# Transformer block: compressed rotary attention, then a top-2 routed expert feed-forward

A Trainium2 kernel in raw Bass, and a series of changes to it. Each change is traced through the code, then its result is given.

The kernel runs `NB` = 16 batches of `S` = 256 tokens through attention in a software pipeline, in which each engine's `step(b, s)` works on several neighbouring batches, on PE and the scalar and vector engines at quarter and head positions (q, g). PE accumulates into PSUM banks such as `pa` and `pb`, the scalar and vector engines empty them, and Pool normalises and scatters each token's row to two expert regions of `dispatched`. Unused rows behind each expert's last token are filled from `padt`. After that, 88 tiles of 128 rows pass through transpose, first layer, Gelu, second layer and a scatter into `results`, with `tin` and `yo` in eight slots and PSUM tiles used in pairs. Every order between engines and DMAs comes from explicit semaphore counts.

## The inputs

The reference program's inputs, by name, type and shape:

~~~text
L0_attn_x: float32 [16, 256, 128]
L0_attn_Wd_q_w: float32 [128, 64]
L0_attn_Wd_q_b: float32 [64]
L0_attn_Wu_q_w: float32 [64, 128]
L0_attn_Wu_q_b: float32 [128]
L0_attn_Wq_r_w: float32 [64, 128]
L0_attn_Wq_r_b: float32 [128]
L0_attn_Wk_r_w: float32 [128, 128]
L0_attn_Wk_r_b: float32 [128]
L0_attn_Wd_kv_w: float32 [128, 64]
L0_attn_Wd_kv_b: float32 [64]
L0_attn_Wu_k_w: float32 [64, 128]
L0_attn_Wu_k_b: float32 [128]
L0_attn_Wu_v_w: float32 [64, 128]
L0_attn_Wu_v_b: float32 [128]
L0_attn_Wo_w: float32 [128, 128]
L0_attn_Wo_b: float32 [128]
L0_ffn_gate_w: float32 [128, 24]
L0_ffn_gate_b: float32 [24]
L0_ffn_w1: float32 [24, 128, 512]
L0_ffn_b1: float32 [24, 512]
L0_ffn_w2: float32 [24, 512, 128]
L0_ffn_b2: float32 [24, 128]
~~~

## The kernel

This version passes the check below. Parts that the changes do not touch are left out, as marked.

~~~python
from contextlib import ExitStack
import numpy as np
import concourse.bass as bass
from concourse import mybir
F32 = mybir.dt.float32
BF16 = mybir.dt.bfloat16
U32 = mybir.dt.uint32
I32 = mybir.dt.int32
ALU = mybir.AluOpType
ACT = mybir.ActivationFunctionType
AX = mybir.AxisListType
P = 128
NB, S, D = 16, 256, 128
H, HD = 16, 8
DQ = 64
NE, DF, TOPK = 24, 512, 2
FC = DF // P
QT = S // P
T = NB * S
NT = T // P
NG = 4
NQ = H // NG
NP = 3
QW = NG * HD
KR = NP * NP * HD
SCALE = float(H + 2 * DQ) ** -0.5
EPS = 1e-5
REG = T + P
ROWW = D + 4
TILES = (TOPK * T + NE * (P - 1)) // P
UNROLL, SLOTS = 8, 8
TILES = -(-TILES // UNROLL) * UNROLL
CHUNK = 4
PADR = 1 + QT
PLAN = 13
C_ID, C_TRI, C_ONE = 0, P, 2 * P
C_COS = 3 * P
C_SIN = C_COS + 2 * S
C_EXP = C_SIN + 2 * S
C_BASE = C_EXP + NE
C_PART = C_BASE + NE
C_PAD = C_PART + 1
NCONST = C_PAD + 1
W_D = 0
W_U = W_D + P
W_KR = W_U + 5 * P
W_O = W_KR + 2 * P
W_G = W_O + P
W_B1 = W_G + NE
W_B = W_B1 + NE * FC
NW = W_B + 7
R_V, R_O, R_G = 0, P, 2 * P
NR = R_G + NE
# ... lines 54 to 81 left out
def build(nc, x_in, w_in, r_in, b2_in, w1_in, w2_in, c_in, rows_in, out):
    with ExitStack() as ctx:
        def sb(name, shape, dt=F32):
            return ctx.enter_context(nc.sbuf_tensor(name, shape, dt))
        def ps(name, shape):
            return ctx.enter_context(nc.psum_tensor(name, shape, F32))
        def sem(name):
            return ctx.enter_context(nc.semaphore(name))
        dispatched = nc.dram_tensor("dispatched", ((NE + 1) * REG, ROWW), F32, kind="Internal").ap()
        parts_out = nc.dram_tensor("parts_out", (2, NP, D * S), BF16, kind="Internal").ap()
        results = nc.dram_tensor("results", (TOPK * T, D), F32, kind="Internal").ap()
# ... lines 93 to 146 left out
        pos = sb("pos", [P, QT * TOPK], U32)
        count = sb("count", [P, 3, NE])
        counti = sb("counti", [P, NE], I32)
        past = sb("past", [P, 2, NE])
        place_ = sb("place_", [P, 4])
        table = sb("table", [1, 2, P], I32)
        ends = sb("ends", [1, NE], I32)
        padt = qkp[:, :, :, :].rearrange("p z i s -> p (z i s)")[:, 0:2 * PADR * ROWW].bitcast(F32).rearrange("p (k w) -> p k w", k=PADR)
        warm = sb("warm", [P, 1])
        gates = sb("gates", [P, NT, TOPK])
        gtmp = sb("gtmp", [P, 2, NT])
        tin = [sb(f"tin{i}", [P, ROWW]) for i in range(SLOTS)]
        ridx = [sb(f"ridx{i}", [P, 1], U32) for i in range(SLOTS)]
# ... lines 160 to 173 left out
        lead_banks = [pa, *(bank[:, :, :].rearrange("p t s -> p (t s)") for bank in s2)]
        def own_columns(i, first):
            v = vm[i][:, :, :, :]
            return bass.AP(tensor=v.tensor, offset=v.offset + first,
# ... lines 178 to 180 left out
        IN_USE = 2 * H * S // DF
        SPREAD = 16 * (NP + 1)
# ... lines 183 to 198 left out
        v_full, vst_done, v_done = sem("v_full"), sem("vst_done"), sem("v_done")
        wo_full, x2_done, ln2_st, rstd2_st, xn2_done = sem("wo_full"), sem("x2_done"), sem("ln2_st"), sem("rstd2_st"), sem("xn2_done")
        centred, twin_done, xc_done = sem("centred"), sem("twin_done"), sem("xc_done")
        x2T_full, x2T_done, gate_full, sc_done = sem("x2T_full"), sem("x2T_done"), sem("gate_full"), sem("sc_done")
        top_st, chosen_done, rank_full, rank_done = sem("top_st"), sem("chosen_done"), sem("rank_full"), sem("rank_done")
        pos_st, idx_done, sent = sem("pos_st"), sem("idx_done"), sem("sent")
        plan_st, table_full, table_done, pads_out, ends_done = sem("plan_st"), sem("table_full"), sem("table_done"), sem("pads_out"), sem("ends_done")
        gate_st, gexp_done = sem("gate_st"), sem("gexp_done")
        tile_in = [sem(f"tile_in{i}") for i in range(SLOTS)]
        tile_out = [sem(f"tile_out{i}") for i in range(SLOTS)]
        tT_full, tT_done, ridx_done, w1_done = sem("tT_full"), sem("tT_done"), sem("ridx_done"), sem("w1_done")
        h_full, gelu_done, y_full, y_done = sem("h_full"), sem("gelu_done"), sem("y_full"), sem("y_done")
        back = [sem(f"back{i}") for i in range(NT // CHUNK)]
        weighed, summed, stored = sem("weighed"), sem("summed"), sem("stored")
        final = [sem(f"final{i}") for i in range(2)]
        def wait(eng, s, value):
            if isinstance(value, int) and value <= 0:
                return
            eng.wait_ge(s, value)
        def known_count(eng, value):
            return value if isinstance(value, int) else eng.compute_val(value)
        def wait_apart(eng, s, value):
            if isinstance(value, int):
                wait(eng, s, value)
                return
            value = known_count(eng, value)
            eng.wait_ge(ld_c, 16)
            eng.wait_ge(s, value)
        def pipeline(eng, step):
            step(0, 0)
            step(1, 1)
            with eng.Fori(0, (NB - 6) // 2) as i:
                for odd in range(2):
                    step(i * 2 + (2 + odd), odd)
            for b in range(NB - 4, NB + 2):
                step(b, b % 2)
        def tile_pipeline(eng, step):
            turns = TILES // UNROLL
            for k in range(UNROLL):
# ... lines 238 to 246 left out
        class Tile:
            def __init__(self, turn, k, ahead):
# ... lines 249 to 251 left out
                self.real = not isinstance(self.n, int) or 0 <= self.n < TILES
        def expert_of(eng, tile):
            return eng.value_load(table[0:1, 0, bass.ds(tile.n, 1)], min_val=0, max_val=NE - 1)
        class Held:
            def __init__(self, b):
                known = isinstance(b, int)
                self.attend, self.lead, self.project, self.normalise = (not known or b + i < NB for i in range(4))
                self.route, self.send = (not known or 0 <= b - i < NB for i in (1, 2))
        def leading(b, s, q):
            return (b, s, q + 2) if q < 2 else (b + 1, 1 - s, q - 2)
        def turning(b, s, q):
            return (b, s, q + 1) if q < NQ - 1 else (b + 1, 1 - s, 0)
        SP_PADS = NE // 2
        def pad(eng, first, last):
            eng.wait_ge(ends_done, 1)
            with eng.Fori(0, (last - first) // 4) as i:
                for k in range(4):
                    end = eng.value_load(ends[0:1, bass.ds(i * 4 + (first + k), 1)], min_val=0, max_val=NE * REG - PADR * P)
                    eng.dma_start(dispatched[bass.ds(end, PADR * P), :].rearrange("(p k) w -> p k w", p=P),
                                  padt).then_inc(pads_out, 16)
        block = ctx.enter_context(nc.Block())
        @block.sync
        def _(sp):
            xv = x_in.rearrange("p (t d) -> p t d", t=NT)
            sp.dma_start(x_all[:, 0:2 * QT, :], xv[:, 0:2 * QT, :]).then_inc(ld_x0, 16)
            sp.dma_start(consts[:, 0:C_COS], c_in[:, 0:C_COS]).then_inc(ld_id, 16)
            sp.dma_start(wts[:, 0:W_O], w_in[:, 0:W_O]).then_inc(ld_w, 16)
            sp.dma_start(wts[:, W_O:NW], w_in[:, W_O:NW]).then_inc(ld_w, 16)
            sp.dma_start(consts[:, C_COS:NCONST], c_in[:, C_COS:NCONST]).then_inc(ld_c, 16)
            sp.dma_start(brow[:, :], r_in.partition_broadcast(P)).then_inc(ld_r, 16)
            sp.dma_start(x_all[:, 2 * QT:NT, :], xv[:, 2 * QT:NT, :]).then_inc(ld_x, 16)
            sp.dma_start(rows[:, :, :], rows_in.rearrange("p (t k) -> p t k", t=NT)).then_inc(ld_x, 16)
            w1v = w1_in.rearrange("p (e f) -> p e f", e=NE)
            w2v = w2_in.rearrange("p (e c d) -> p e c d", e=NE, c=FC)
            def store_parts(m):
                done, read = known_count(sp, m + 1), known_count(sp, m * SPREAD)
                wait(sp, part3_done, done)
                wait(sp, spread_in, read)
                sp.dma_start(parts_out.rearrange("z i (p s) -> p (z i) s", s=S),
                             qkp[:, :, :, :].rearrange("p z i s -> p (z i) s")).then_inc(stored_parts, 16)
# ... lines 292 to 306 left out
            def step(b, s):
                held = Held(b)
                for q in range(NQ):
                    if held.lead if q == NQ - 1 else held.attend:
                        add_maxima(*turning(b, s, q))
                    if q == 0 and held.lead and not (isinstance(b, int) and b == 0):
                        spread_rows(b + 1, 1 - s)
                    if q == 1 and held.project and not (isinstance(b, int) and b < 2):
                        e = (b - 2) * (NE // (NB - 4))
                        sp.dma_start(w1[:, bass.ds(e, NE // (NB - 4)), 0:DF], w1v[:, bass.ds(e, NE // (NB - 4)), :]).then_inc(ld_w1, 16)
                    if q == 1 and isinstance(b, int) and b < 2:
                        e = slice(b * NE // 2, (b + 1) * NE // 2)
                        sp.dma_start(w1[:, e, DF:DF + D], b2_in.partition_broadcast(P).rearrange("p (e d) -> p e d", e=NE)[:, e, :]
                                     ).then_inc(ld_b2, 16)
                    if q == 1 and isinstance(b, int) and NB - 4 <= b < NB:
                        n = (NE - IN_USE) // 4
                        e = IN_USE + n * (b - (NB - 4))
                        sp.dma_start(w2[:, e:e + n, :, :], w2v[:, e:e + n, :, :]).then_inc(ld_w2, 16)
                if held.project:
                    store_parts(b + 2)
            sp.wait_ge(neg_st, 2)
            store_parts(0)
            spread_rows(0, 0)
            store_parts(1)
            add_maxima(0, 0, 0)
            spread_rows(1, 1)
            pipeline(sp, step)
            def second_weights(first, last):
                for e in range(first, last, 4):
                    sp.dma_start(w2[:, e:e + 4, :, :], w2v[:, e:e + 4, :, :]).then_inc(ld_w2, 16)
            sp.wait_ge(s2_full, NB * H)
            second_weights(0, IN_USE // 2)
            pad(sp, 0, SP_PADS)
            sp.dma_start(dispatched[NE * REG:NE * REG + P, :], padt[:, 0, :]).then_inc(pads_out, 16)
            second_weights(IN_USE // 2, IN_USE)
            sp.wait_ge(table_done, 1)
            sp.wait_ge(sent, QT * TOPK * 16 * NB)
            def step(turn, k):
                t = Tile(turn, k, 0)
                if not t.real:
                    return
                first = sp.value_load(table[0:1, 1, bass.ds(t.n, 1)], min_val=0, max_val=NE * REG)
                wait(sp, ridx_done, t.n - (SLOTS - 1))
                sp.dma_start(tin[t.slot][:, :], dispatched[bass.ds(first, P), :]).then_inc(tile_in[t.slot], 16)
            tile_pipeline(sp, step)
            for u in range(SLOTS):
                sp.wait_ge(tile_out[u], 16 * (TILES // SLOTS))
            sp.wait_ge(w1_done, TILES)
            rv = results.rearrange("(t p k) d -> p t (k d)", p=P, k=TOPK)
            for c in range(NT // CHUNK):
# ... lines 357 to 363 left out
        def _(pe):
# ... lines 365 to 372 left out
            def turn_max(m, s, j):
                wait(pe, split_done, m * NQ + (j + 1))
                wait(pe, mt_done, m * NQ + j)
                for t in range(QT):
                    mm = nc.tensor.matmul(mturn[:, t * P:(t + 1) * P], mxp[j % 2][:, t, :, :].rearrange("p i g -> p (i g)"),
                                          ident16[:, :], start=True, stop=True)
                mm.then_inc(mt_full, 1)
            def pass2(b, s, h):
                if h % NG == 0:
                    wait(pe, max_in[h // NG], (b + 1) * 16)
                wait(pe, exp_done, b * H + (h - 1))
                for t in range(QT):
                    mm = nc.tensor.matmul(s2[h % 2][:, t, :], krows[s][0:KR + NP, h, t * P:(t + 1) * P],
                                          qrows[s][0:KR + NP, h, :], start=True, stop=True)
                mm.then_inc(s2_full, 1)
            def weigh(b, s, h):
                r, i = divmod(h // 2, NG)
                if h == 0:
                    wait(pe, v_done, b + 1)
                    wait(pe, pv_done, b)
                wait(pe, exp_done, b * H + (h + 2))
                for t in range(QT):
                    for c in range(2):
                        mm = nc.tensor.matmul(pv[2 * QW * c:2 * QW * (c + 1), r, :],
                                              vm[s][:, t, 2 * r + c, 2 * QW * i:2 * QW * (i + 1)],
                                              pr[h // NG % 2][:, h % NG + c, t, :],
                                              start=(i == 0 and t == 0), stop=(i == NG - 1 and t == QT - 1), skip_group_check=True)
                mm.then_inc(pv_full, 2)
            def x_turned(b):
                wait(pe, xn_done, b + 1)
                wait(pe, vst_done, b)
                for t in range(QT):
                    mm = nc.tensor.transpose(pb[:, t * P:(t + 1) * P], xn[:, t, :], ident)
                mm.then_inc(xT_full, 1)
            def compress(b):
                wait(pe, xT_done, b + 1)
                nc.tensor.matmul(pb[:, 0:S], wts[:, W_D:W_D + P], xnT[:, :], start=True, stop=True).then_inc(ct_full, 1)
# ... lines 410 to 422 left out
            def project_out(b):
                wait(pe, norm_st, b + 1)
                wait(pe, rank_done, b + 1)
                for t in range(QT):
                    mm = nc.tensor.matmul(pa[:, t * P:(t + 1) * P], outT[:, t * P:(t + 1) * P],
# ... lines 428 to 434 left out
            def gate(b):
                wait(pe, x2T_done, b + 1)
                for t in range(QT):
                    mm = nc.tensor.matmul(pa[:, t * NE:(t + 1) * NE], xn2T[:, t * P:(t + 1) * P],
                                          wts[:, W_G:W_G + NE], start=True, stop=True)
                mm.then_inc(gate_full, 1)
            def rank(b):
                wait(pe, chosen_done, b + 1)
                w = QT * NE
                nc.tensor.matmul(pa[:, 0:w], tri16[:, :], chosen[:, :, :].rearrange("p t e -> p (t e)"),
                                 start=True, stop=False, skip_group_check=True)
                nc.tensor.matmul(pa[:, NE:w], one16[:, :], chosen[:, 0, :], start=False, stop=False, skip_group_check=True)
                nc.tensor.matmul(pa[:, w:w + NE], one16[:, :], chosen[:, 0, :], start=False, stop=False, skip_group_check=True)
                nc.tensor.matmul(pa[:, w:w + NE], one16[:, :], chosen[:, 1, :], start=False, stop=True,
                                 skip_group_check=True).then_inc(rank_full, 1)
            def step(b, s):
                held = Held(b)
                for h in range(H):
                    q, g = divmod(h, NG)
                    if held.attend if q < 2 else held.lead:
                        m, ms, j = leading(b, s, q)
                        pass1(m, ms, NG * j + g)
                    if held.attend:
                        pass2(b, s, h)
                    if g == 1 and (held.lead if q == NQ - 1 else held.attend):
                        turn_max(*turning(b, s, q))
                    if held.send and (q, g) == (1, 1):
                        rank(b - 2)
                    if held.project and (q, g) == (0, 1):
                        x_turned(b + 2)
                    if g % 2 == 1:
                        if q == 0 and held.route:
                            weigh(b - 1, 1 - s, H - NG + g - 1)
                        elif q > 0 and held.attend:
                            weigh(b, s, h - NG - 1)
                    if held.project:
                        if (q, g) == (0, 2):
                            compress(b + 2)
                        elif (q, g) == (1, 1):
                            wait(pe, ct_done, b + 3)
                            rotary(b + 2, 0, r1_full, pb)
                        elif (q, g) == (2, 0):
                            wait(pe, r1_done, b + 3)
                            rotary(b + 2, 1, r2_full, pb)
                        elif (q, g) == (2, 3):
                            wait(pe, r2_done, b + 3)
                            plain(b + 2, pb)
                        elif (q, g) == (3, 1):
                            wait(pe, qk_done, b + 3)
                            values(b + 2)
                    if held.send:
                        if (q, g) == (0, 0):
                            gate(b - 2)
                    if held.route:
                        if (q, g) == (2, 2):
                            project_out(b - 1)
                        elif (q, g) == (3, 3):
                            x2_turned(b - 1, 1 - s)
            pe.wait_ge(ld_id, 16)
            pe.wait_ge(ld_w, 32)
# ... lines 495 to 513 left out
            pipeline(pe, step)
            pe.wait_ge(plan_st, PLAN)
            pe.wait_ge(rank_done, NB + 1)
            for i in range(2):
                mm = nc.tensor.transpose(pa[0:1, i * P:(i + 1) * P], place_[:, i:i + 1], ident)
            mm.then_inc(table_full, 1)
            pe.wait_ge(table_done, 1)
            pe.wait_ge(ld_w2, 16 * (4 + IN_USE // 4))
            def turn_tile(t):
                wait(pe, tile_in[t.slot], (t.round + 1) * 16)
                nc.tensor.transpose(tps[t.pair][:, 0:P], tin[t.slot][:, 0:D], ident).then_inc(tT_full, 1)
            def hidden(t):
                wait(pe, tT_done, t.n + 1)
                for c in range(FC):
                    mm = nc.tensor.matmul(hps[t.pair][:, :, :].rearrange("p a s -> p (a s)")[:, c * P:(c + 1) * P],
                                          w1s[t.slot % 4][:, c * P:(c + 1) * P], tT[t.pair], start=True, stop=True)
                mm.then_inc(h_full, 1)
            def result(t, e):
                wait(pe, gelu_done, t.n + 1)
                wait(pe, y_done, t.n - 1)
                for c in range(FC):
                    mm = nc.tensor.matmul(yps[t.pair][:, 0, 0:D], hT[t.pair][:, c, :],
                                          w2[:, bass.ds(e, 1), c, :].rearrange("p o d -> p (o d)"), start=(c == 0), stop=(c == FC - 1))
                mm.then_inc(y_full, 1)
            def tile_step(turn, k):
                after, now, before = Tile(turn, k, 1), Tile(turn, k, 0), Tile(turn, k, -1)
                if before.real:
                    e = expert_of(pe, before)
                if after.real:
                    turn_tile(after)
                if now.real:
                    hidden(now)
                if before.real:
                    result(before, e)
# ... lines 548 to 550 left out
        def _(act):
# ... lines 552 to 557 left out
            def take_maxima(m, j):
                wait(act, mt_full, m * NQ + (j + 1))
                if j < 2:
                    wait(act, max_in[j + 2], m * 16)
                else:
                    wait(act, max_in[j - 2], (m + 1) * 16)
                nc.scalar.copy(mrow[j % 2][:, :], mturn).then_inc(mt_done, 1)
            def first_part(b):
                wait(act, qk_done, b + 1)
                wait(act, stored_parts, b * 16)
                nc.scalar.copy(qkp[:, :, 0, :], qk[:, :].rearrange("p (z s) -> p z s", z=2)).then_inc(part1_done, 1)
            def second_part(b):
                wait(act, rest_done, b + 1)
                nc.scalar.copy(qkp[:, :, 1, :], rest[:, :].rearrange("p (z s) -> p z s", z=2)).then_inc(part2_done, 1)
# ... lines 572 to 574 left out
            def take_ct(b):
                wait(act, ct_full, b + 1)
                nc.scalar.activation(ct[:, :], pb[:, 0:S], ACT.Identity, bias=wts[:, W_B:W_B + 1]).then_inc(ct_done, 1)
            def take_weighted(b):
                wait(act, pv_full, (b + 1) * H)
                wait(act, part3_done, min(b + 3, NB) if isinstance(b, int) else b + 3)
                nc.scalar.copy(weighed_sb, pv[:, :, :]).then_inc(pv_done, 1)
            def spread_sums(b):
                wait(act, pv_done, b + 1)
                wait(act, norm_st, b)
                for j in range(NQ):
                    r = QW * (2 * (j % 2) + 1)
                    last = nc.scalar.copy(sums[QW * j:QW * (j + 1), :], weighed_sb[r:r + QW, j // 2, :])
                last.then_inc(sums_done, 1)
            def spread_weighted(b):
                wait(act, wo_full, b)
                for j in range(NQ):
                    r = 2 * QW * (j % 2)
                    last = nc.scalar.copy(outT[QW * j:QW * (j + 1), :], weighed_sb[r:r + QW, j // 2, :])
                last.then_inc(nums_done, 1)
            def take_x2T(b):
                wait(act, x2T_full, b + 1)
                nc.scalar.copy(xn2T[:, :], pa[:, 0:S]).then_inc(x2T_done, 1)
            def step(b, s):
                held = Held(b)
                for h in range(H):
                    q, g = divmod(h, NG)
                    if g == 1 and (held.lead if q == NQ - 1 else held.attend):
                        m, _, j = turning(b, s, q)
                        take_maxima(m, j)
                    if held.attend:
                        exponents(b, h)
                    if held.route and (q, g) == (3, 3) and not (isinstance(b, int) and b == NB):
                        take_x2T(b - 1)
                    if held.project:
                        if (q, g) == (0, 1):
                            wait(act, vst_done, b + 2)
                            take_xT(b + 2)
                        elif (q, g) == (0, 3):
                            take_ct(b + 2)
                        elif (q, g) == (3, 1):
                            first_part(b + 2)
                        elif (q, g) == (3, 2):
                            second_part(b + 2)
                    if held.route:
                        if (q, g) == (0, 3):
                            take_weighted(b - 1)
                            spread_sums(b - 1)
                        elif (q, g) == (1, 2):
                            spread_weighted(b - 1)
# ... lines 625 to 629 left out
                take_xT(m)
                take_ct(m)
                first_part(m)
                second_part(m)
            take_maxima(0, 0)
            pipeline(act, step)
            pad(act, SP_PADS, NE)
            act.wait_ge(gate_st, 1)
            nc.scalar.activation(gtmp[:, 1, :], gtmp[:, 0, :], ACT.Exp).then_inc(gexp_done, 1)
            act.wait_ge(gexp_done, 1)
            nc.scalar.activation(warm[:, :], gtmp[:, 1, 0:1], ACT.Gelu)
            act.wait_ge(table_done, 1)
            def tile_step(turn, k):
                t = Tile(turn, k, 0)
                if not t.real:
                    return
                e = expert_of(act, t)
                wait(act, h_full, t.n + 1)
                for c in range(FC):
                    last = nc.scalar.activation(hT[t.pair][:, c, :], hps[t.pair][:, :, :].rearrange("p a s -> p (a s)")[:, c * P:(c + 1) * P],
                                                ACT.Gelu, bias=wts[:, bass.ds(e * FC + (W_B1 + c), 1)])
                last.then_inc(gelu_done, 1)
            tile_pipeline(act, tile_step)
            act.wait_ge(gate_st, 4)
            for c in range(NT // CHUNK):
                act.wait_ge(back[c], 16)
                for i in range(CHUNK):
                    t = c * CHUNK + i
                    y = chunk(c)[:, i, 1, :]
                    last = nc.scalar.activation(y, y, ACT.Copy, scale=gates[:, t, 1:2])
                last.then_inc(weighed, 1)
        @block.vector
        def _(dve):
# ... lines 663 to 676 left out
            def split_third(m, j):
                xp = mxp[j % 2]
                wait(dve, split_st, (m * NQ + j) * 3 + 3)
                nc.vector.tensor_tensor(xp[:, :, 2, :], mrest[:, :, :], xp[:, :, 1, :], ALU.subtract).then_inc(split_done, 1)
            def split_maxima(m, j):
                split_first(m, j)
                split_second(m, j)
                split_third(m, j)
            def stats_x(first, last):
                for t in range(first, last):
                    nc.vector.bn_stats(st1[:, t, :], x_all[:, t, :]).then_inc(ln1_st, 1)
                dve.wait_ge(ln1_st, first + last)
                for t in range(first, last):
                    nc.vector.bn_aggr(mv1[:, t, :], st1[:, t, :]).then_inc(ln1_st, 1)
            def normalise_x(b):
                dve.wait_ge(rstd1_st, 2 if b < 2 else 4)
                wait(dve, xT_full, b)
                for t in range(QT):
                    last = nc.vector.tensor_scalar(xn[:, t, :], x_all[:, bass.ds(b * QT + t, 1), :].rearrange("p o d -> p (o d)"),
                                                   mv1[:, bass.ds(b * QT + t, 1), 0:1].rearrange("p o d -> p (o d)"),
                                                   rstd1[:, bass.ds(b * QT + t, 1)], ALU.subtract, ALU.mult)
                last.then_inc(xn_done, 1)
            def take_rotary(b, full, turn, col, done, free, bank):
                wait(dve, full, b + 1)
# ... lines 701 to 709 left out
            def leave(b):
                wait(dve, part1_done, b + 1)
                wait(dve, part3_done, b)
                nc.vector.tensor_tensor(rest[:, :].rearrange("p (z s) -> p z s", z=2), qk[:, :].rearrange("p (z s) -> p z s", z=2),
                                        qkp[:, :, 0, :], ALU.subtract).then_inc(rest_done, 1)
            def take_values(b):
                wait(dve, v_full, b + 1)
                wait(dve, v_done, b)
                nc.vector.tensor_tensor(vst[:, :, :], pb[:, 0:S].rearrange("p (t d) -> p t d", t=QT),
                                        brow[:, None, R_V:R_V + P].broadcast_to([P, QT, D]), ALU.add).then_inc(vst_done, 1)
            INV = 4
            def invert_sums(b, t):
                if t == 0:
                    wait(dve, sums_done, b + 1)
                some = sums[:, t * S // INV:(t + 1) * S // INV]
                nc.vector.reciprocal(some, some).then_inc(inv_st, 1)
# ... lines 726 to 729 left out
            def take_out(b):
                wait(dve, wo_full, b + 1)
                wait(dve, xb_done, b + 1)
                xs = x_all[:, bass.ds(b * QT, QT), :]
                nc.vector.tensor_tensor(xs, pa[:, 0:S].rearrange("p (t d) -> p t d", t=QT), xs, ALU.add).then_inc(x2_done, 1)
# ... lines 735 to 742 left out
            TOP = 7
# ... lines 744 to 751 left out
            def best_experts(b):
                wait_apart(dve, top_st, b * TOP + 2)
                for t in range(QT):
                    nc.vector.max_index(arg8[:, t, :], top8[:, t, :], sc[:, t, :]).then_inc(top_st, 1)
                nc.vector.tensor_copy(top_all[:, bass.ds(b * QT, QT), :], top8[:, :, 0:TOPK]).then_inc(top_st, 1)
            def expert_numbers(b):
                wait(dve, top_st, b * TOP + 5)
# ... lines 759 to 768 left out
            POS = 3
            def next_rows(b, s):
                wait(dve, rank_full, b + 1)
                wait(dve, rank_done, b + 1)
                nc.vector.tensor_tensor(rk[s][:, :, :], pa[:, 0:(QT + 1) * NE].rearrange("p (t e) -> p t e", e=NE),
                                        rk[1 - s][:, QT:QT + 1, :].broadcast_to([P, QT + 1, NE]), ALU.add).then_inc(rank_done, 1)
            def choose_rows(b, s):
                wait(dve, rank_done, b + 2)
                nc.vector.tensor_tensor(ohrk[:, :, :].rearrange("p (t k) e -> p t k e", k=TOPK),
                                        oh[:, :, :].rearrange("p (t k) e -> p t k e", k=TOPK),
                                        rk[s][:, 0:QT, None, :].broadcast_to([P, QT, TOPK, NE]), ALU.mult).then_inc(pos_st, 1)
            def sum_rows(b):
                wait(dve, pos_st, b * POS + 1)
                nc.vector.tensor_reduce(posf[:, :], ohrk[:, :, :], AX.X, ALU.add).then_inc(pos_st, 1)
            def place(b):
                wait(dve, pos_st, b * POS + 2)
                nc.vector.tensor_copy(pos[:, :], posf[:, :]).then_inc(pos_st, 1)
            def make_padding():
                dve.wait_ge(stored_parts, NB * 16)
                nc.vector.memset(padt, 0.0).then_inc(pad_st, 1)
                dve.wait_ge(pad_st, 1)
                nc.vector.tensor_copy(padt[:, :, D].bitcast(U32),
                                      consts[:, C_PAD:C_PAD + 1].broadcast_to([P, PADR])).then_inc(pad_st, 1)
            def mark_ends(s):
                dve.wait_ge(pad_st, 2)
                dve.wait_ge(rank_done, NB)
                nc.vector.tensor_copy(ends[:, :], rk[s][0:1, QT, :]).then_inc(ends_done, 1)
            def step(b, s):
                held = Held(b)
                for h in range(H):
                    q, g = divmod(h, NG)
                    straight = isinstance(b, int) and b >= NB
                    if isinstance(b, int) and b == 0 and q < 2 and g == 0:
                        stats_x((10 + 3 * q) * QT, (13 + 3 * q) * QT)
                    if held.project and (q, g) == (3, 2):
                        leave(b + 2)
                    if (q, g) == (3, 0):
                        if held.project:
                            take_qk(b + 2, pb)
                        if held.route:
                            row_means(b - 1)
# ... lines 810 to 815 left out
                    if held.send:
# ... lines 817 to 822 left out
                        elif (q, g) == (0, 3):
                            expert_numbers(b - 2)
                        elif (q, g) == (1, 1):
                            next_rows(b - 2, s)
                            if straight:
                                if b == NB:
                                    mark_ends(s)
                                choose_rows(b - 2, s)
                                sum_rows(b - 2)
                                place(b - 2)
                        elif (q, g) == (1, 2) and not straight:
                            sum_rows(b - 2)
                    if held.project:
                        if (q, g) == (1, 2):
                            take_rotary(b + 2, r1_full, turn1, C_COS, r1_done, True, pb)
                        elif (q, g) == (2, 1):
                            take_rotary(b + 2, r2_full, turn2, C_SIN, r2_done, False, pb)
                        elif (q, g) == (3, 3):
                            take_values(b + 2)
                    if held.route:
                        if (q, g) == (1, 1):
                            invert_sums(b - 1, 0)
                            invert_sums(b - 1, 1)
                        elif (q, g) == (1, 3):
                            invert_sums(b - 1, 2)
                        elif (q, g) == (2, 0):
                            invert_sums(b - 1, 3)
                        elif (q, g) == (2, 3):
                            take_out(b - 1)
                    if leads and g == NG - 1:
                        split_second(m, j)
                    if held.send:
                        if (q, g) == (0, 3):
                            mark(b - 2)
                        elif (q, g) == (1, 1) and not straight:
                            choose_rows(b - 2, s)
                        elif (q, g) == (1, 2) and not straight:
                            place(b - 2)
                    if isinstance(b, int) and b == NB - 1 and (q, g) == (2, 0):
                        make_padding()
                    if leads and g == NG - 1:
                        split_third(m, j)
                    if held.send and (q, g) == (0, 3):
                        mark_tokens(b - 2)
                    if held.route:
                        if (q, g) == (2, 0):
                            normalise_out(b - 1)
                        elif (q, g) == (2, 3):
                            row_stats(b - 1)
                        elif (q, g) == (3, 3) and isinstance(b, int) and b == NB:
                            dve.wait_ge(x2T_full, NB)
                            nc.vector.tensor_copy(xn2T[:, :], pa[:, 0:S]).then_inc(x2T_done, 1)
            links = [0]
            def link(ins):
                links[0] += 1
                ins.then_inc(plan_st, 1)
                dve.wait_ge(plan_st, links[0])
            nc.vector.memset(vm[0][:, :, :, :], 0.0).then_inc(set_v, 1)
            nc.vector.memset(pay[:, :, :, D:ROWW], 0.0).then_inc(set_v, 1)
# ... lines 882 to 889 left out
            nc.vector.tensor_copy(one16[:, :], consts[:, C_ONE:C_ONE + P]).then_inc(set_v, 1)
            nc.vector.tensor_copy(rk[1][:, QT, :], consts[:, C_BASE:C_BASE + NE]).then_inc(rank_done, 1)
            dve.wait_ge(set_v, 4)
            nc.vector.memset(own_columns(1, QW), 1.0).then_inc(set_v, 1)
# ... lines 894 to 926 left out
            after = rk[(NB - 1) % 2][:, QT, :]
            dve.wait_ge(rank_done, NB + 1)
            link(nc.vector.tensor_tensor(count[:, 0, :], after, consts[:, C_BASE:C_BASE + NE], ALU.subtract))
            link(nc.vector.tensor_scalar(counti[:, :], count[:, 0, :], float(P - 1), None, ALU.add))
# ... lines 931 to 942 left out
            assert links[0] == PLAN
            dve.wait_ge(table_full, 1)
            nc.vector.tensor_copy(table[:, :, :].rearrange("p a s -> p (a s)"), pa[0:1, 0:2 * P]).then_inc(table_done, 1)
            nc.vector.tensor_tensor(gtmp[:, 0, :], top_all[:, :, 1], top_all[:, :, 0], ALU.subtract).then_inc(gate_st, 1)
            dve.wait_ge(table_done, 1)
            def take_tile(t):
                wait(dve, tT_full, t.n + 1)
                nc.vector.tensor_copy(tT[t.pair], tps[t.pair][:, 0:P]).then_inc(tT_done, 1)
                wait(dve, tile_out[t.slot], t.round * 16)
                nc.vector.tensor_copy(ridx[t.slot][:, :], tin[t.slot][:, D:D + 1].bitcast(U32)).then_inc(ridx_done, 1)
            def take_weights(t, e):
                wait(dve, y_done, t.n - 3)
                nc.vector.tensor_copy(w1s[t.slot % 4], w1[:, bass.ds(e, 1), :].rearrange("p o f -> p (o f)")).then_inc(w1_done, 1)
            def take_result(t):
                wait(dve, y_full, t.n + 1)
                nc.vector.tensor_tensor(yo[t.slot][:, :], yps[t.pair][:, 0, 0:D], w1s[t.slot % 4][:, DF:DF + D], ALU.add).then_inc(y_done, 1)
            def tile_step(turn, k):
                later, after, before = Tile(turn, k, 2), Tile(turn, k, 1), Tile(turn, k, -1)
                if after.real:
                    take_tile(after)
                if later.real:
                    take_weights(later, expert_of(dve, later))
                if before.real:
                    take_result(before)
            dve.wait_ge(ld_b2, 32)
            dve.wait_ge(ld_w1, 16 * (NB - 4))
            for t in (Tile(0, 0, 0), Tile(0, 0, 1)):
                take_weights(t, expert_of(dve, t))
# ... lines 971 to 979 left out
            for c in range(NT // CHUNK):
# ... lines 981 to 983 left out
                for i in range(CHUNK):
                    t = c * CHUNK + i
                    last = nc.vector.scalar_tensor_tensor(y[:, i, 0, :], y[:, i, 0, :], gates[:, t, 0:1], y[:, i, 1, :],
                                                          ALU.mult, ALU.add)
                last.then_inc(summed, 1)
                if c % 2 == 1:
                    dve.wait_ge(summed, c + 1)
# ... lines 991 to 993 left out
        def _(pool):
# ... lines 995 to 999 left out
            def deviation_rows(b):
                wait(pool, ln2_st, (b + 1) * 2 * QT)
                deviation(mv2[:, :, 1], ve2[:, :], rstd2[:, :], rstd2_st, b * 2)
            def deviation_x(first, last, before):
                pool.wait_ge(ln1_st, 2 * last)
                deviation(mv1[:, first:last, 1], ve1[:, first:last], rstd1[:, first:last], rstd1_st, before)
            def add_out_bias(b):
# ... lines 1007 to 1034 left out
            def normalise_x(b):
                if isinstance(b, int) and b < 5:
                    pool.wait_ge(rstd1_st, 8 if b == 4 else 6)
                wait_apart(pool, xT_full, b)
                nc.gpsimd.tensor_tensor(xn[:, :, :], x_all[:, bass.ds(b * QT, QT), :],
                                        mv1[:, bass.ds(b * QT, QT), 0:1].broadcast_to([P, QT, D]), ALU.subtract).then_inc(xc_done, 1)
                wait_apart(pool, xc_done, b - 2)
                nc.gpsimd.tensor_tensor(xn[:, :, :], xn[:, :, :], rstd1[:, bass.ds(b * QT, QT), None].broadcast_to([P, QT, D]),
# ... lines 1043 to 1047 left out
                                      vst[:, :, :].rearrange("p t (j g d) -> p (t j) g d", j=NQ, g=NG)).then_inc(v_done, 1)
            def send(b, s):
                wait(pool, twin_done, b + 1)
                nc.gpsimd.tensor_copy(pay[:, :, :, D].bitcast(U32),
                                      rows[:, bass.ds(b * QT, QT), :]).then_inc(idx_done, 1)
                wait(pool, idx_done, b + 1)
                if isinstance(b, int) and b == NB - 1:
                    pool.wait_ge(pads_out, 16 * (NE + 1))
                wait_apart(pool, pos_st, (b + 1) * 3)
                for t in range(QT):
                    for k in range(TOPK):
                        n = t * TOPK + k
                        nc.gpsimd.indirect_dma_start(
                            dispatched, bass.IndirectOffsetOnAxis(ap=pos[:, n:n + 1], axis=0),
                            pay[:, t, k, :], None).then_inc(sent, 16)
            def step(b, s):
                held = Held(b)
                if isinstance(b, int) and b == 1:
                    deviation_x(10 * QT, NT, 6)
                if held.project:
                    add_out_bias(b + 2)
                if held.normalise:
                    normalise_x(b + 3)
                if held.lead:
                    give_values(b + 1, 1 - s)
                if held.project:
                    add_biases(b + 2)
                if held.send:
                    send(b - 2, s)
                if held.project:
                    sum_turns(b + 2)
                if held.route:
                    deviation_rows(b - 1)
                    normalise_rows(b - 1)
                if held.project:
                    third_part(b + 2)
                if held.route:
                    twin_rows(b - 1)
# ... lines 1086 to 1111 left out
            def tile_step(turn, k):
                t = Tile(turn, k, -1)
                if not t.real:
                    return
                wait_apart(pool, y_done, t.n + 1)
                nc.gpsimd.indirect_dma_start(results, bass.IndirectOffsetOnAxis(ap=ridx[t.slot][:, 0:1], axis=0),
                                             yo[t.slot][:, :], None, bounds_check=TOPK * T - 1,
                                             oob_is_err=False).then_inc(tile_out[t.slot], 16)
# ... lines 1120 to 1124 left out
def kernel(**inputs):
# ... lines 1126 to 1131 left out
    def col(v):
        return v.reshape(-1, 1)
# ... lines 1134 to 1151 left out
    aps = [nc.dram_tensor("in_" + k, v.shape, mybir.dt.from_np(v.dtype), kind="ExternalInput").ap() for k, v in arrays.items()]
    out = nc.dram_tensor("out", (P, NT * D), F32, kind="ExternalOutput").ap()
# ... lines 1154 to 1158 left out
~~~

## The check

Each version is built for the chip and then run in the instruction-level simulator with its race detector on. The run must end, and the outputs must be finite and agree with the reference within bounds. A version can fail by a data race (a PSUM bank conflict among them), a semaphore race, a deadlock, NaN or inf, wrong values, a read of memory that it has not written, or a refusal by the build. The simulator fills memory that was never written with NaN and refuses most reads of bytes that still belong to an earlier tile.

## Change 1, to the kernel above

~~~diff
--- before.py
+++ after.py
@@ -521,9 +521,12 @@
             pe.wait_ge(ld_w2, 16 * (4 + IN_USE // 4))
             def turn_tile(t):
                 wait(pe, tile_in[t.slot], (t.round + 1) * 16)
+                wait(pe, tT_done, t.n - 1)
                 nc.tensor.transpose(tps[t.pair][:, 0:P], tin[t.slot][:, 0:D], ident).then_inc(tT_full, 1)
             def hidden(t):
                 wait(pe, tT_done, t.n + 1)
+                wait(pe, w1_done, t.n + 1)
+                wait(pe, gelu_done, t.n - 1)
                 for c in range(FC):
                     mm = nc.tensor.matmul(hps[t.pair][:, :, :].rearrange("p a s -> p (a s)")[:, c * P:(c + 1) * P],
                                           w1s[t.slot % 4][:, c * P:(c + 1) * P], tT[t.pair], start=True, stop=True)
~~~

The change makes PE wait in `turn_tile` for `tT_done`, and in `hidden` for `w1_done` and `gelu_done`, before each tile's transpose and first-layer matmuls. Two things are to be checked: whether each new count is reached by work that does not itself depend on the waiting PE instruction, and whether the counts cover the last reader of `tps` and `hps` and the writer of `w1s`.

In step n PE calls `turn_tile` for tile n + 1, `hidden` for tile n and `result` for tile n - 1. For tile n + 1 the new wait asks for `tT_done` >= n, and `hidden` of tile n - 1 already waited for that value one step earlier. For `hidden` of tile n, `gelu_done` >= n - 1 was awaited by `result` of tile n - 2 in the step before. `w1_done` >= n + 1 needs `take_weights` of tile n, which DVE calls in its step n - 2. Ahead of it there stand `take_tile` of tile n - 1 and `take_result` of tile n - 4, which need PE work of steps n - 2 and n - 3. No count depends on the PE instruction that waits for it.

`tT_done` is raised by the copy that reads `tps`, and `gelu_done` by the last of four activations that read `hps`. A count of t.n - 1 includes tile t.n - 2, the previous user of the same `t.pair`. `w1_done` is raised by the copy into `w1s[t.slot % 4]`, so t.n + 1 includes this tile's weights. Each count has one incrementing engine, and all three cover what they guard.

Verdict: it passes the check.

Result: the version passed the check.

## Change 2, to the kernel above

~~~diff
--- before.py
+++ after.py
@@ -645,6 +645,7 @@
                     return
                 e = expert_of(act, t)
                 wait(act, h_full, t.n + 1)
+                wait(act, y_full, t.n - 1)
                 for c in range(FC):
                     last = nc.scalar.activation(hT[t.pair][:, c, :], hps[t.pair][:, :, :].rearrange("p a s -> p (a s)")[:, c * P:(c + 1) * P],
                                                 ACT.Gelu, bias=wts[:, bass.ds(e * FC + (W_B1 + c), 1)])
@@ -800,7 +801,7 @@
                     straight = isinstance(b, int) and b >= NB
                     if isinstance(b, int) and b == 0 and q < 2 and g == 0:
                         stats_x((10 + 3 * q) * QT, (13 + 3 * q) * QT)
-                    if held.project and (q, g) == (3, 2):
+                    if held.project and (q, g) == (3, 3):
                         leave(b + 2)
                     if (q, g) == (3, 0):
                         if held.project:
~~~

The change makes the scalar engine wait for `y_full` before it rewrites `hT`, and moves `leave(b + 2)` on the vector engine from (3, 2) to (3, 3). Two things are to be checked: whether `rest_done` is reached while the scalar engine waits in `second_part` at (3, 2), and whether `y_full` at `t.n - 1` covers the last read of `hT[t.pair]` without a cycle.

At (3, 2) `second_part(b + 2)` waits for `rest_done` >= b + 3, raised by `leave(b + 2)`. `leave` itself waits for `part1_done` >= b + 3, raised by `first_part(b + 2)`, which ACT issues at (3, 1), and for `part3_done` >= b + 2, the count of batch b + 1. In its new place it heads the (3, 3) iteration, ahead of `take_values(b + 2)`. ACT has issued `exponents(b, 14)` before it stops, and PE's `pass2(b, s, 15)` asks only for `exp_done` >= b * 16 + 14, so PE goes on. DVE reaches `leave`, and ACT is released.

ACT's tile n rewrites `hT[t.pair]`, last read by `result` of tile n - 2, whose final matmul takes `y_full` to n - 1. PE issues that in step n - 1, ahead of `hidden` of tile n. The Trainium skill's page "TensorE: Matmul & The Clock Gate" states that matmuls complete in program order, so the existing `h_full` >= n + 1 already implies the new count. That `result` needs `gelu_done` >= n - 1 and `y_done` >= n - 3, both from earlier tiles, so there is no cycle.

Verdict: it passes the check.

Result: the version passed the check.

## Change 3, to the kernel above

~~~diff
--- before.py
+++ after.py
@@ -31,7 +31,7 @@
 UNROLL, SLOTS = 8, 8
 TILES = -(-TILES // UNROLL) * UNROLL
 CHUNK = 4
-PADR = 1 + QT
+PADR = 1 + 2 * QT
 PLAN = 13
 C_ID, C_TRI, C_ONE = 0, P, 2 * P
 C_COS = 3 * P
@@ -150,7 +150,7 @@
         past = sb("past", [P, 2, NE])
         place_ = sb("place_", [P, 4])
         table = sb("table", [1, 2, P], I32)
-        ends = sb("ends", [1, NE], I32)
+        ends = sb("ends", [1, 2, NE], I32)
         padt = qkp[:, :, :, :].rearrange("p z i s -> p (z i s)")[:, 0:2 * PADR * ROWW].bitcast(F32).rearrange("p (k w) -> p k w", k=PADR)
         warm = sb("warm", [P, 1])
         gates = sb("gates", [P, NT, TOPK])
@@ -261,14 +261,15 @@
             return (b, s, q + 2) if q < 2 else (b + 1, 1 - s, q - 2)
         def turning(b, s, q):
             return (b, s, q + 1) if q < NQ - 1 else (b + 1, 1 - s, 0)
-        SP_PADS = NE // 2
-        def pad(eng, first, last):
-            eng.wait_ge(ends_done, 1)
+        EARLY, SP_PADS = 8, 16
+        def pad(eng, late, first, last):
+            tiles = PADR - QT * late
+            eng.wait_ge(ends_done, 1 + late)
             with eng.Fori(0, (last - first) // 4) as i:
                 for k in range(4):
-                    end = eng.value_load(ends[0:1, bass.ds(i * 4 + (first + k), 1)], min_val=0, max_val=NE * REG - PADR * P)
-                    eng.dma_start(dispatched[bass.ds(end, PADR * P), :].rearrange("(p k) w -> p k w", p=P),
-                                  padt).then_inc(pads_out, 16)
+                    end = eng.value_load(ends[0:1, late, bass.ds(i * 4 + (first + k), 1)], min_val=0, max_val=NE * REG - tiles * P)
+                    eng.dma_start(dispatched[bass.ds(end, tiles * P), :].rearrange("(p k) w -> p k w", p=P),
+                                  padt[:, 0:tiles, :]).then_inc(pads_out, 16)
         block = ctx.enter_context(nc.Block())
         @block.sync
         def _(sp):
@@ -334,10 +335,11 @@
             def second_weights(first, last):
                 for e in range(first, last, 4):
                     sp.dma_start(w2[:, e:e + 4, :, :], w2v[:, e:e + 4, :, :]).then_inc(ld_w2, 16)
+            pad(sp, 0, 0, EARLY)
+            sp.dma_start(dispatched[NE * REG:NE * REG + P, :], padt[:, 0, :]).then_inc(pads_out, 16)
             sp.wait_ge(s2_full, NB * H)
             second_weights(0, IN_USE // 2)
-            pad(sp, 0, SP_PADS)
-            sp.dma_start(dispatched[NE * REG:NE * REG + P, :], padt[:, 0, :]).then_inc(pads_out, 16)
+            pad(sp, 1, EARLY, SP_PADS)
             second_weights(IN_USE // 2, IN_USE)
             sp.wait_ge(table_done, 1)
             sp.wait_ge(sent, QT * TOPK * 16 * NB)
@@ -633,7 +635,7 @@
                 second_part(m)
             take_maxima(0, 0)
             pipeline(act, step)
-            pad(act, SP_PADS, NE)
+            pad(act, 1, SP_PADS, NE)
             act.wait_ge(gate_st, 1)
             nc.scalar.activation(gtmp[:, 1, :], gtmp[:, 0, :], ACT.Exp).then_inc(gexp_done, 1)
             act.wait_ge(gexp_done, 1)
@@ -789,10 +791,10 @@
                 dve.wait_ge(pad_st, 1)
                 nc.vector.tensor_copy(padt[:, :, D].bitcast(U32),
                                       consts[:, C_PAD:C_PAD + 1].broadcast_to([P, PADR])).then_inc(pad_st, 1)
-            def mark_ends(s):
+            def mark_ends(b, s):
                 dve.wait_ge(pad_st, 2)
-                dve.wait_ge(rank_done, NB)
-                nc.vector.tensor_copy(ends[:, :], rk[s][0:1, QT, :]).then_inc(ends_done, 1)
+                dve.wait_ge(rank_done, b)
+                nc.vector.tensor_copy(ends[:, b - (NB - 1), :], rk[s][0:1, QT, :]).then_inc(ends_done, 1)
             def step(b, s):
                 held = Held(b)
                 for h in range(H):
@@ -826,7 +828,7 @@
                             next_rows(b - 2, s)
                             if straight:
                                 if b == NB:
-                                    mark_ends(s)
+                                    mark_ends(b, s)
                                 choose_rows(b - 2, s)
                                 sum_rows(b - 2)
                                 place(b - 2)
@@ -860,6 +862,7 @@
                             place(b - 2)
                     if isinstance(b, int) and b == NB - 1 and (q, g) == (2, 0):
                         make_padding()
+                        mark_ends(b, s)
                     if leads and g == NG - 1:
                         split_third(m, j)
                     if held.send and (q, g) == (0, 3):
@@ -1051,8 +1054,8 @@
                 nc.gpsimd.tensor_copy(pay[:, :, :, D].bitcast(U32),
                                       rows[:, bass.ds(b * QT, QT), :]).then_inc(idx_done, 1)
                 wait(pool, idx_done, b + 1)
-                if isinstance(b, int) and b == NB - 1:
-                    pool.wait_ge(pads_out, 16 * (NE + 1))
+                if isinstance(b, int) and b >= NB - 2:
+                    pool.wait_ge(pads_out, 16 * (1 + (EARLY if b == NB - 2 else NE)))
                 wait_apart(pool, pos_st, (b + 1) * 3)
                 for t in range(QT):
                     for k in range(TOPK):
~~~

The change pads eight experts one batch earlier with longer pads, splits `ends` into an early and a late row, and makes `send` wait on `pads_out` for the last two batches. Two things are to be checked: whether `pads_out` at `16 * (1 + EARLY)` proves that every early pad has landed, and whether `PADR` tiles fit `padt` and cover the rows still to be sent.

`pad(sp, 0, 0, EARLY)` issues eight DMAs and the copy to the spare region one more, each with `then_inc(pads_out, 16)`. That makes 144, the value `send(NB - 2)` awaits. `pad(sp, 1, EARLY, SP_PADS)` and `pad(act, 1, SP_PADS, NE)` raise the same semaphore. They are gated by `ends_done` >= 2, which DVE's `mark_ends(b, s)` gives at (1, 1) of step 16, and on SP also by `s2_full`. Pool's `send(14)` runs in step 16 too, so late pads can be in flight while it waits.

The Trainium skill's page "DMA: Bandwidth & Descriptors" says that increments of a later DMA can fill a shared count before an earlier DMA has landed. With eight of the first nine landed, `pads_out` is 128, and one late pad from ACT takes it to 144. The wait may pass with an early pad still in flight.

`padt` takes 2 * 5 * 132 = 1320 of 1536 elements, and 5 * 128 = 640 rows cover 256 + 256 + 128, so the size holds. Those 640 rows include the ones `send(14)` writes, and a late landing overwrites tokens with padding.

Verdict: it fails with a semaphore race.

Result: the version failed with a semaphore race.

~~~text
SemaphoreRace: Pool (I-8141) waits for semaphore $179 pads_out >= 144, which can be met by SP (I-308) (incremented it to 16), SP (I-328) (incremented it to 32), SP (I-348) (incremented it to 48), SP (I-368) (incremented it to 64), SP (I-308) (incremented it to 80), SP (I-328) (incremented it to 96), SP (I-348) (incremented it to 112), SP (I-368) (incremented it to 128), SP (I-371) (incremented it to 144) and also by SP (I-348) (incremented it to 48), SP (I-368) (incremented it to 64), SP (I-308) (incremented it to 80), SP (I-328) (incremented it to 96), SP (I-348) (incremented it to 112), SP (I-368) (incremented it to 128), SP (I-371) (incremented it to 144), Activation (I-4506) (incremented it to 160), SP (I-402) (incremented it to 176): on hardware the wait may pass after either.
~~~

## Change 4, to the kernel above

~~~diff
--- before.py
+++ after.py
@@ -947,6 +947,7 @@
             dve.wait_ge(table_done, 1)
             def take_tile(t):
                 wait(dve, tT_full, t.n + 1)
+                wait(dve, h_full, t.n - 1)
                 nc.vector.tensor_copy(tT[t.pair], tps[t.pair][:, 0:P]).then_inc(tT_done, 1)
                 wait(dve, tile_out[t.slot], t.round * 16)
                 nc.vector.tensor_copy(ridx[t.slot][:, :], tin[t.slot][:, D:D + 1].bitcast(U32)).then_inc(ridx_done, 1)
@@ -955,6 +956,7 @@
                 nc.vector.tensor_copy(w1s[t.slot % 4], w1[:, bass.ds(e, 1), :].rearrange("p o f -> p (o f)")).then_inc(w1_done, 1)
             def take_result(t):
                 wait(dve, y_full, t.n + 1)
+                wait(dve, tile_out[t.slot], t.round * 16)
                 nc.vector.tensor_tensor(yo[t.slot][:, :], yps[t.pair][:, 0, 0:D], w1s[t.slot % 4][:, DF:DF + D], ALU.add).then_inc(y_done, 1)
             def tile_step(turn, k):
                 later, after, before = Tile(turn, k, 2), Tile(turn, k, 1), Tile(turn, k, -1)
~~~

The change makes the vector engine wait for `h_full` before `take_tile` rewrites `tT`, and for `tile_out` before `take_result` rewrites `yo`. Two things are to be checked: whether `h_full` can reach `t.n - 1` without the `take_tile` that waits for it, and whether `tile_out[t.slot]` at `t.round * 16` marks the end of the scatter that last read `yo[t.slot]`.

DVE calls `take_tile` for tile n in its step n - 1. The new wait asks for `h_full` >= n - 1, raised by `hidden` of tile n - 2, the last reader of the same `tT[t.pair]`. PE issues that in its step n - 2, where it needs `tT_done` >= n - 1, given by `take_tile` of tile n - 2, already behind DVE. The `result` of tile n - 4 that precedes it on PE needs `y_done` >= n - 5, from `take_result` of tile n - 6, also behind DVE. The count is reached without the waiting `take_tile`.

Pool issues one scatter from `yo[t.slot]` per tile, each adding 16 to `tile_out[t.slot]`. A slot returns after `SLOTS` = 8 tiles, so in round r exactly r scatters precede and `t.round * 16` is their full total. The scatter of this tile waits for `y_done` >= t.n + 1, which this very `take_result` raises, so no later increment can fill the count. The previous scatter waits for `take_result` of tile n - 8, which is already behind DVE. `take_tile` of the same tile already waited for this value two DVE steps earlier, before it wrote `ridx`.

Verdict: it passes the check.

Result: the version passed the check.

## Change 5, on top of change 1

~~~diff
--- before.py
+++ after.py
@@ -346,6 +346,7 @@
                 if not t.real:
                     return
                 first = sp.value_load(table[0:1, 1, bass.ds(t.n, 1)], min_val=0, max_val=NE * REG)
+                wait(sp, tT_full, t.n - (SLOTS - 1))
                 wait(sp, ridx_done, t.n - (SLOTS - 1))
                 sp.dma_start(tin[t.slot][:, :], dispatched[bass.ds(first, P), :]).then_inc(tile_in[t.slot], 16)
             tile_pipeline(sp, step)
@@ -458,17 +459,15 @@
                         pass2(b, s, h)
                     if g == 1 and (held.lead if q == NQ - 1 else held.attend):
                         turn_max(*turning(b, s, q))
-                    if held.send and (q, g) == (1, 1):
-                        rank(b - 2)
-                    if held.project and (q, g) == (0, 1):
-                        x_turned(b + 2)
                     if g % 2 == 1:
                         if q == 0 and held.route:
                             weigh(b - 1, 1 - s, H - NG + g - 1)
                         elif q > 0 and held.attend:
                             weigh(b, s, h - NG - 1)
                     if held.project:
-                        if (q, g) == (0, 2):
+                        if (q, g) == (0, 0):
+                            x_turned(b + 2)
+                        elif (q, g) == (0, 2):
                             compress(b + 2)
                         elif (q, g) == (1, 1):
                             wait(pe, ct_done, b + 3)
@@ -485,6 +484,8 @@
                     if held.send:
                         if (q, g) == (0, 0):
                             gate(b - 2)
+                        elif (q, g) == (1, 0):
+                            rank(b - 2)
                     if held.route:
                         if (q, g) == (2, 2):
                             project_out(b - 1)
@@ -617,7 +618,7 @@
                             take_ct(b + 2)
                         elif (q, g) == (3, 1):
                             first_part(b + 2)
-                        elif (q, g) == (3, 2):
+                        elif (q, g) == (3, 3):
                             second_part(b + 2)
                     if held.route:
                         if (q, g) == (0, 3):
@@ -648,6 +649,7 @@
                     return
                 e = expert_of(act, t)
                 wait(act, h_full, t.n + 1)
+                wait(act, y_full, t.n - 1)
                 for c in range(FC):
                     last = nc.scalar.activation(hT[t.pair][:, c, :], hps[t.pair][:, :, :].rearrange("p a s -> p (a s)")[:, c * P:(c + 1) * P],
                                                 ACT.Gelu, bias=wts[:, bass.ds(e * FC + (W_B1 + c), 1)])
@@ -803,7 +805,7 @@
                     straight = isinstance(b, int) and b >= NB
                     if isinstance(b, int) and b == 0 and q < 2 and g == 0:
                         stats_x((10 + 3 * q) * QT, (13 + 3 * q) * QT)
-                    if held.project and (q, g) == (3, 2):
+                    if held.project and (q, g) == (3, 3):
                         leave(b + 2)
                     if (q, g) == (3, 0):
                         if held.project:
@@ -843,13 +845,8 @@
                         elif (q, g) == (3, 3):
                             take_values(b + 2)
                     if held.route:
-                        if (q, g) == (1, 1):
-                            invert_sums(b - 1, 0)
-                            invert_sums(b - 1, 1)
-                        elif (q, g) == (1, 3):
-                            invert_sums(b - 1, 2)
-                        elif (q, g) == (2, 0):
-                            invert_sums(b - 1, 3)
+                        if (q, g) in ((1, 1), (1, 2), (1, 3), (2, 0)):
+                            invert_sums(b - 1, h - NG - 1)
                         elif (q, g) == (2, 3):
                             take_out(b - 1)
                     if leads and g == NG - 1:
@@ -950,6 +947,7 @@
             dve.wait_ge(table_done, 1)
             def take_tile(t):
                 wait(dve, tT_full, t.n + 1)
+                wait(dve, h_full, t.n - 1)
                 nc.vector.tensor_copy(tT[t.pair], tps[t.pair][:, 0:P]).then_inc(tT_done, 1)
                 wait(dve, tile_out[t.slot], t.round * 16)
                 nc.vector.tensor_copy(ridx[t.slot][:, :], tin[t.slot][:, D:D + 1].bitcast(U32)).then_inc(ridx_done, 1)
@@ -958,6 +956,7 @@
                 nc.vector.tensor_copy(w1s[t.slot % 4], w1[:, bass.ds(e, 1), :].rearrange("p o f -> p (o f)")).then_inc(w1_done, 1)
             def take_result(t):
                 wait(dve, y_full, t.n + 1)
+                wait(dve, tile_out[t.slot], t.round * 16)
                 nc.vector.tensor_tensor(yo[t.slot][:, :], yps[t.pair][:, 0, 0:D], w1s[t.slot % 4][:, DF:DF + D], ALU.add).then_inc(y_done, 1)
             def tile_step(turn, k):
                 later, after, before = Tile(turn, k, 2), Tile(turn, k, 1), Tile(turn, k, -1)
~~~

The change moves `x_turned`, `rank`, `second_part`, `leave` and one `invert_sums` call to other places in the step, and adds waits to the expert tiles. Two things are to be checked: whether `vst_done` and `chosen_done` reach the counts that the earlier `x_turned` and `rank` need without later PE work, and whether `leave` reaches `rest_done` without work queued behind `second_part` at (3, 3).

At (0, 0) of step b, `x_turned(b + 2)` waits for `xn_done` >= b + 3 and `vst_done` >= b + 2. Pool's `normalise_x(b + 2)` belongs to step b - 1. `take_values(b + 1)` runs at (3, 3) of step b - 1, from `values(b + 1)` at (3, 1), so its PE input is earlier. `rank(b - 2)` at (1, 0) waits for `chosen_done` >= b - 1. On DVE the calls `expert_numbers`, `mark` and `mark_tokens` for b - 2 stand at (0, 3), and PE has issued `gate(b - 2)` and its whole (0, 3) iteration before (1, 0). Neither wait needs later PE work.

`leave(b + 2)` heads DVE's (3, 3) iteration. It waits for `part1_done` >= b + 3, from ACT's `first_part(b + 2)` at (3, 1), and for `part3_done` >= b + 2, batch b + 1's count. Both lie ahead of `second_part` at (3, 3).

For h = 5 to 8, `h - NG - 1` gives 0 to 3, each quarter once. The tile waits name tiles n - 2 or n - 8, the last users of each pair or slot, and none of them needs the instruction that waits.

Verdict: it passes the check.

Result: the version passed the check.

## Change 6, to the kernel above

~~~diff
--- before.py
+++ after.py
@@ -31,7 +31,7 @@
 UNROLL, SLOTS = 8, 8
 TILES = -(-TILES // UNROLL) * UNROLL
 CHUNK = 4
-PADR = 1 + QT
+PADR = 1 + 2 * QT
 PLAN = 13
 C_ID, C_TRI, C_ONE = 0, P, 2 * P
 C_COS = 3 * P
@@ -150,7 +150,7 @@
         past = sb("past", [P, 2, NE])
         place_ = sb("place_", [P, 4])
         table = sb("table", [1, 2, P], I32)
-        ends = sb("ends", [1, NE], I32)
+        ends = sb("ends", [1, 2, NE], I32)
         padt = qkp[:, :, :, :].rearrange("p z i s -> p (z i s)")[:, 0:2 * PADR * ROWW].bitcast(F32).rearrange("p (k w) -> p k w", k=PADR)
         warm = sb("warm", [P, 1])
         gates = sb("gates", [P, NT, TOPK])
@@ -202,7 +202,7 @@
         x2T_full, x2T_done, gate_full, sc_done = sem("x2T_full"), sem("x2T_done"), sem("gate_full"), sem("sc_done")
         top_st, chosen_done, rank_full, rank_done = sem("top_st"), sem("chosen_done"), sem("rank_full"), sem("rank_done")
         pos_st, idx_done, sent = sem("pos_st"), sem("idx_done"), sem("sent")
-        plan_st, table_full, table_done, pads_out, ends_done = sem("plan_st"), sem("table_full"), sem("table_done"), sem("pads_out"), sem("ends_done")
+        plan_st, table_full, table_done, pads_out, ends_done = sem("plan_st"), sem("table_full"), sem("table_done"), [sem(f"pads_out{i}") for i in range(2)], sem("ends_done")
         gate_st, gexp_done = sem("gate_st"), sem("gexp_done")
         tile_in = [sem(f"tile_in{i}") for i in range(SLOTS)]
         tile_out = [sem(f"tile_out{i}") for i in range(SLOTS)]
@@ -261,14 +261,15 @@
             return (b, s, q + 2) if q < 2 else (b + 1, 1 - s, q - 2)
         def turning(b, s, q):
             return (b, s, q + 1) if q < NQ - 1 else (b + 1, 1 - s, 0)
-        SP_PADS = NE // 2
-        def pad(eng, first, last):
-            eng.wait_ge(ends_done, 1)
+        EARLY, SP_PADS = 8, 16
+        def pad(eng, late, first, last):
+            tiles = PADR - QT * late
+            eng.wait_ge(ends_done, 1 + late)
             with eng.Fori(0, (last - first) // 4) as i:
                 for k in range(4):
-                    end = eng.value_load(ends[0:1, bass.ds(i * 4 + (first + k), 1)], min_val=0, max_val=NE * REG - PADR * P)
-                    eng.dma_start(dispatched[bass.ds(end, PADR * P), :].rearrange("(p k) w -> p k w", p=P),
-                                  padt).then_inc(pads_out, 16)
+                    end = eng.value_load(ends[0:1, late, bass.ds(i * 4 + (first + k), 1)], min_val=0, max_val=NE * REG - tiles * P)
+                    eng.dma_start(dispatched[bass.ds(end, tiles * P), :].rearrange("(p k) w -> p k w", p=P),
+                                  padt[:, 0:tiles, :]).then_inc(pads_out[late], 16)
         block = ctx.enter_context(nc.Block())
         @block.sync
         def _(sp):
@@ -334,10 +335,11 @@
             def second_weights(first, last):
                 for e in range(first, last, 4):
                     sp.dma_start(w2[:, e:e + 4, :, :], w2v[:, e:e + 4, :, :]).then_inc(ld_w2, 16)
+            pad(sp, 0, 0, EARLY)
+            sp.dma_start(dispatched[NE * REG:NE * REG + P, :], padt[:, 0, :]).then_inc(pads_out[0], 16)
             sp.wait_ge(s2_full, NB * H)
             second_weights(0, IN_USE // 2)
-            pad(sp, 0, SP_PADS)
-            sp.dma_start(dispatched[NE * REG:NE * REG + P, :], padt[:, 0, :]).then_inc(pads_out, 16)
+            pad(sp, 1, EARLY, SP_PADS)
             second_weights(IN_USE // 2, IN_USE)
             sp.wait_ge(table_done, 1)
             sp.wait_ge(sent, QT * TOPK * 16 * NB)
@@ -633,7 +635,7 @@
                 second_part(m)
             take_maxima(0, 0)
             pipeline(act, step)
-            pad(act, SP_PADS, NE)
+            pad(act, 1, SP_PADS, NE)
             act.wait_ge(gate_st, 1)
             nc.scalar.activation(gtmp[:, 1, :], gtmp[:, 0, :], ACT.Exp).then_inc(gexp_done, 1)
             act.wait_ge(gexp_done, 1)
@@ -789,10 +791,10 @@
                 dve.wait_ge(pad_st, 1)
                 nc.vector.tensor_copy(padt[:, :, D].bitcast(U32),
                                       consts[:, C_PAD:C_PAD + 1].broadcast_to([P, PADR])).then_inc(pad_st, 1)
-            def mark_ends(s):
+            def mark_ends(b, s):
                 dve.wait_ge(pad_st, 2)
-                dve.wait_ge(rank_done, NB)
-                nc.vector.tensor_copy(ends[:, :], rk[s][0:1, QT, :]).then_inc(ends_done, 1)
+                dve.wait_ge(rank_done, b)
+                nc.vector.tensor_copy(ends[:, b - (NB - 1), :], rk[s][0:1, QT, :]).then_inc(ends_done, 1)
             def step(b, s):
                 held = Held(b)
                 for h in range(H):
@@ -826,7 +828,7 @@
                             next_rows(b - 2, s)
                             if straight:
                                 if b == NB:
-                                    mark_ends(s)
+                                    mark_ends(b, s)
                                 choose_rows(b - 2, s)
                                 sum_rows(b - 2)
                                 place(b - 2)
@@ -860,6 +862,7 @@
                             place(b - 2)
                     if isinstance(b, int) and b == NB - 1 and (q, g) == (2, 0):
                         make_padding()
+                        mark_ends(b, s)
                     if leads and g == NG - 1:
                         split_third(m, j)
                     if held.send and (q, g) == (0, 3):
@@ -1051,8 +1054,10 @@
                 nc.gpsimd.tensor_copy(pay[:, :, :, D].bitcast(U32),
                                       rows[:, bass.ds(b * QT, QT), :]).then_inc(idx_done, 1)
                 wait(pool, idx_done, b + 1)
+                if isinstance(b, int) and b == NB - 2:
+                    pool.wait_ge(pads_out[0], 16 * (EARLY + 1))
                 if isinstance(b, int) and b == NB - 1:
-                    pool.wait_ge(pads_out, 16 * (NE + 1))
+                    pool.wait_ge(pads_out[1], 16 * (NE - EARLY))
                 wait_apart(pool, pos_st, (b + 1) * 3)
                 for t in range(QT):
                     for k in range(TOPK):
~~~

The change pads eight experts one batch earlier with longer pads, splits `ends` into two rows, and gives early and late pads separate `pads_out` semaphores. Two things are to be checked: whether the `pads_out[0]` and `pads_out[1]` counts equal all the DMAs issued on each, and whether each early pad starts behind the rows already sent and lands before `send(NB - 2)` writes over it.

`pad(sp, 0, 0, EARLY)` issues eight DMAs and the spare-region copy one, all on `pads_out[0]`: 9 * 16 = 144, equal to `16 * (EARLY + 1)`. `pad(sp, 1, EARLY, SP_PADS)` and `pad(act, 1, SP_PADS, NE)` issue eight each on `pads_out[1]`: 256, equal to `16 * (NE - EARLY)`. Each wait is the whole total of its semaphore, so it passes only when every pad of that group has landed.

At step 15 `mark_ends` waits for `rank_done` >= 15, the startup copy plus `next_rows` of batches 0 to 13, and copies `rk[s][0:1, QT, :]` into row 0 of `ends`. Early pads thus begin behind batch 13. Five tiles are 640 rows: 256 for batch 14, 256 for batch 15 and 128 to fill a tile. `send(14)` waits for `pads_out[0]`. Row 1 is taken after `rank_done` >= 16, so late pads of three tiles, 256 + 128 rows, begin behind batch 14 and land before `send(15)`. `padt` takes 1320 of the 1536 elements in `qkp`, after `stored_parts` >= 256. All padding lands first and covers what remains.

Verdict: it passes the check.

Result: the version passed the check.

## Change 7, on top of change 5

~~~diff
--- before.py
+++ after.py
@@ -459,15 +459,17 @@
                         pass2(b, s, h)
                     if g == 1 and (held.lead if q == NQ - 1 else held.attend):
                         turn_max(*turning(b, s, q))
+                    if held.send and (q, g) == (1, 1):
+                        rank(b - 2)
+                    if held.project and (q, g) == (0, 1):
+                        x_turned(b + 2)
                     if g % 2 == 1:
                         if q == 0 and held.route:
                             weigh(b - 1, 1 - s, H - NG + g - 1)
                         elif q > 0 and held.attend:
                             weigh(b, s, h - NG - 1)
                     if held.project:
-                        if (q, g) == (0, 0):
-                            x_turned(b + 2)
-                        elif (q, g) == (0, 2):
+                        if (q, g) == (0, 2):
                             compress(b + 2)
                         elif (q, g) == (1, 1):
                             wait(pe, ct_done, b + 3)
~~~

The change puts `rank(b - 2)` at (1, 1) and moves `x_turned(b + 2)` from (0, 0) to (0, 1) in the PE step, leaving the later `held.send` branch as it stands. Two things are to be checked: whether `rank_full` advances once per batch, as `next_rows` counts it, with `pa` stable while read, and whether `x_turned` fills `pb` before `take_xT` and `compress` use it.

The diff adds `rank(b - 2)` at (1, 1), and the branch `elif (q, g) == (1, 0):` still calls `rank(b - 2)`. The last matmul of each call adds 1 to `rank_full`, so a batch now adds 2, while `next_rows` for batch b waits for b + 1. Batch 0 is ranked in step 2. The call at (1, 0) makes `rank_full` 1, and `rank_done` is 1 from the startup copy, so DVE reads `pa[:, 0:(QT + 1) * NE]`, 72 columns. PE goes on to (1, 1), where the second `rank(0)` waits only for `chosen_done` >= 1, already met, and writes the same 72 columns of `pa`. DVE's wait covers the first call alone.

`x_turned(b + 2)` at (0, 1) waits for `vst_done` >= b + 2 and then fills `pb`. `compress(b + 2)` at (0, 2) waits for `xT_done` >= b + 3, so this move holds.

The Trainium skill's page "PSUM — Partial Sum Buffer" says that a PE write and a VectorE read of one bank and quadrant at once collide. From batch 1 on the count also runs ahead of its own `rank`, but batch 0 already races.

Verdict: it fails with a data race.

Result: the version failed with a data race.

~~~text
PsumBankConflict: PSUM bank conflict (core 0): DVE READ(pa) and the earlier PE WRITE(pa) both use PSUM bank 5, partitions 0-31, and nothing orders them: the earlier instruction is PE instruction #315 and engine DVE is only synchronized with PE instructions through #307. Two engines may not access one 2048-byte PSUM bank within the same 32-partition quadrant at the same time, reads included and whether or not their bytes overlap (here partitions 0-127 on PE and 0-127 on DVE): the bank is one single-ported RAM per partition and the hardware does not arbitrate. On trn2 the NEFF runs to completion and NRT reports TRAINIUM_NC_ERROR_TYPE_PSUM_COLLISION (NRT_EXEC_COMPLETED_WITH_ERR, code 1004), a colliding read can return corrupted data and a colliding Activation or DVE write is mostly dropped; measured for every pairing of a PE write, an Activation read or write and a DVE read or write in one block, clean across quadrants and across banks. Order the two with a semaphore wait, or put them on different banks. (neuron-cc's scheduler fences such pairs, in a pass concourse does not run; Tile serializes the accesses to each PSUM bank.)
[cut]
~~~
